# A change to a kernel

A Trainium2 kernel in raw Bass. Each change is traced through the code before it is run; then its result is given, and at the end why.

## The inputs

The reference program's inputs, by name, type and shape:

~~~text
x: float32 [12500, 128]
src: int32 [200000]
dst: int32 [200000]
edge_weight1: float32 [200000, 1]
L0_gnn_W1: float32 [256, 256]
L0_gnn_b1: float32 [256]
L0_gnn_W2: float32 [512, 128]
L0_gnn_b2: float32 [128]
L1_gnn_W_in: float32 [128, 128]
L1_gnn_b_in: float32 [128]
L1_gnn_Wq: float32 [2, 128, 128]
L1_gnn_bq: float32 [2, 128]
L1_gnn_Wk: float32 [2, 128, 128]
L1_gnn_bk: float32 [2, 128]
L1_gnn_Wv: float32 [2, 128, 128]
L1_gnn_bv: float32 [2, 128]
L1_gnn_We: float32 [2, 1, 128]
L1_gnn_Wskip: float32 [2, 128, 128]
L1_gnn_bskip: float32 [2, 128]
L1_gnn_Wbeta: float32 [2, 384, 1]
L1_gnn_bn_gamma: float32 [2, 128]
L1_gnn_bn_beta: float32 [2, 128]
~~~

## The kernel

This version passes the check below. Parts that the changes do not touch are left out, as marked.

~~~python
from contextlib import ExitStack, contextmanager
import concourse.bass as bass
from concourse import mybir
ALU = mybir.AluOpType
ACT = mybir.ActivationFunctionType
AX_X = mybir.AxisListType.X
F32 = mybir.dt.float32
I32 = mybir.dt.int32
P = 128
N = 12500
E = 200000
D = 128
HID = 256
HEADS = 4
C = D // HEADS
LAYERS = 2
EPS = 1e-5
BIG = 1e30
NB = -(-N // P)
NP = NB * P
CH = 32
GR = 4
KG = CH // GR
STEPS = -(-(-(-E // P) + NB - 1) // (P)) * P
STEPS = STEPS if STEPS % (2 * CH) == 0 else STEPS + CH
NC_ = STEPS // CH
PAIRS = NC_ // 2
SJ = STEPS // P
HALVES = ((0, SJ // 2), (SJ // 2, SJ))
RW = 3 * P + 2
GB = 7
NG = NB // GB
GN = GB * P
QW = D + HEADS
AW = HEADS * (C + 2)
MW = D + 1
RING = 2 * CH
# ... lines 38 to 45 left out
EARLY = 8
SUM_BANKS = 4
# ... lines 48 to 50 left out
class Chain:
    def __init__(self, eng, sem):
        self.eng, self.sem, self.base, self.n = eng, sem, 0, 0
    def link(self, ins):
        self.n += 1
        ins.then_inc(self.sem, 1)
        self.eng.wait_ge(self.sem, self.base + self.n)
    def mark(self, ins):
        self.n += 1
        ins.then_inc(self.sem, 1)
        return self.n
    def need(self, mark):
        self.eng.wait_ge(self.sem, self.base + mark)
# ... lines 64 to 72 left out
def room(nc, phase):
    with ExitStack() as ctx:
        def sb(name, shape, dt=F32):
            return ctx.enter_context(nc.sbuf_tensor(f"{phase}_{name}", shape, dt))
        def psum(name, shape):
            return ctx.enter_context(nc.psum_tensor(f"{phase}_{name}", shape, F32))
        sems = []
        def sem(name):
            sems.append(nc.alloc_semaphore(f"{phase}_{name}"))
            return sems[-1]
# ... lines 83 to 87 left out
def bc(ap, dim, shape):
    return ap.unsqueeze(dim).to_broadcast(shape)
def declare(nc, t, ctx):
    def dram(name, shape, dt=F32):
        return nc.dram_tensor(name, shape, dt, kind="Internal").ap()
    def sb(name, shape, dt=F32):
        return ctx.enter_context(nc.sbuf_tensor(name, shape, dt))
# ... lines 95 to 99 left out
    t.end_d = dram("last_step_group_of_block", [NB], I32)
# ... lines 101 to 105 left out
    t.h_d = dram("sage_in", [NP, D])
    t.p_d = dram("sage_hidden_projected", [NP, D])
    t.r_d = dram("sage_own_part", [NP, D])
    t.u_d = dram("sage_own_hidden", [2, P, NP])
    t.g_d = dram("sage_hidden_transposed", [2, P, NP])
    t.z_d = dram("logits_and_x", [NP, D])
# ... lines 112 to 117 stand in the diff
    t.ident = sb("identity", [P, P])
    t.minus = sb("minus_partition", [P, 1])
# ... lines 120 to 122 left out
def declare_sums(nc, t, ctx):
    t.acc = ctx.enter_context(nc.sbuf_tensor("sums", [P, NB * AW], F32))
def setup_phase(nc, t, x, edge_rows, last_dst):
    with room(nc, "setup") as (sb, psum, sem):
# ... lines 127 to 133 left out
        part = sb("part", [P, 1])
# ... lines 135 to 153 left out
        need = sb("need", [SJ, P], I32)
# ... lines 155 to 173 left out
        ps = psum("ps_turn", [P, 4, 512])
# ... lines 175 to 184 left out
        with nc.Block() as block:
            @block.sync
            def _(sp):
                with nc.allow_non_contiguous_dma("small tables"):
                    sp.dma_start(lastd[:, :], last_dst.partition_broadcast(P)).then_inc(last_in, 16)
# ... lines 190 to 212 left out
            def _(pool):
                pool.iota(t.iota[:, :], [[1, P]], 0, 0, allow_small_or_imprecise_dtypes=True).then_inc(iotas, 1)
                pool.iota(part[:, :], [[0, 1]], 0, 1, allow_small_or_imprecise_dtypes=True).then_inc(iotas, 1)
# ... lines 216 to 218 left out
                pool.iota(first[:, :], [[P, SJ]], 1 - NB, 0, allow_small_or_imprecise_dtypes=True).then_inc(iotas, 1)
# ... lines 220 to 344 left out
            def _(act):
                def copies(n):
                    for j in range(*HALVES[n]):
# ... lines 348 to 350 left out
                        act.activation(srec_i[:, P * j:P * j + P], ps[:, j % 4, RK * P:4 * P], ACT.Copy).then_inc(copied, 1)
# ... lines 352 to 376 left out
    last = NG // 2 - 1
# ... lines 378 to 459 left out
class OwnHidden:
# ... lines 461 to 465 left out
        self.hT = sb("own_hT", [P, SPAN])
# ... lines 467 to 469 left out
        self.w_in, self.turned, self.copied, self.made, self.taken = (
            sem(f"own_{k}") for k in ("w_in", "turned", "copied", "made", "taken"))
# ... lines 472 to 497 left out
    def scalar(self, act, turn):
# ... lines 499 to 510 left out
        if not (isinstance(n, int) and n == 0):
# ... lines 512 to 515 left out
            for c in range(2):
                act.activation(self.out[:, b, c, :], self.psH[:, c, :], ACT.Identity,
                               bias=self.b1s[:, c:c + 1]).then_inc(self.taken, 1)
# ... lines 519 to 524 left out
class OwnOutput:
# ... lines 526 to 532 left out
        self.ps = psum("ps_own_out", [P, 512])
        self.w_in, self.ones_ready, self.made, self.taken = (sem(f"own_{k}") for k in ("w_in", "ones_ready", "made", "taken"))
# ... lines 535 to 540 left out
    def tensor(self, pe, turn):
# ... lines 542 to 545 left out
        if not (isinstance(n, int) and n >= SPANS):
# ... lines 547 to 549 left out
            for j in range(2):
                at = self.ps[:, D * j:D * j + D]
# ... lines 552 to 575 left out
def sage_edges(nc, t, table, src_cols, tag, own, weight, bias):
    with room(nc, tag) as (sb, psum, sem):
        own = own(t, weight, bias, sb, psum, sem)
# ... lines 579 to 584 left out
        need = sb("need", [1, STEPS // EARLY], I32)
# ... lines 586 to 588 left out
        ps = psum("ps_sums", [P, SUM_BANKS * 512])
# ... lines 590 to 595 left out
        with nc.Block() as block:
# ... lines 597 to 658 left out
            def _(act):
                def release(c, k):
# ... lines 661 to 666 left out
                    act.wait_ge(sel_built, KG * c + k + 1)
                    act.sem_inc(sel_ready, 1)
                def build(c, h, k, used):
                    if used is not None:
                        act.wait_ge(sums_ready, KG * used + k + 1)
                    lo = h * CH + k * GR
                    for i in range(GR):
                        act.activation(sel[:, lo + i, :], t.iota[:, :], ACT.Abs,
                                       bias=rel[:, bass.ds(c * CH + (k * GR + i), 1)], scale=-1.0).then_inc(away_ready, 1)
# ... lines 676 to 702 left out
            def _(dve):
                chain = Chain(dve, chain_v)
                def flush(block, b):
# ... lines 706 to 708 left out
                    dve.memset(ps[:, b * 512:b * 512 + MW], 0.0).then_inc(bank_free, 1)
                own.vector(dve)
                dve.memset(msg[:, :].rearrange("p (s w) -> p s w", w=MW)[:, :, D:MW], 1.0).then_inc(ones_set, 1)
                for b in range(SUM_BANKS):
                    dve.memset(ps[:, b * 512:b * 512 + MW], 0.0).then_inc(bank_free, 1)
# ... lines 714 to 721 left out
            def _(pe):
                places = [pe.alloc_register(f"{tag}_slot{i}") for i in range(CH // 2)]
                banks = [pe.alloc_register(f"{tag}_bank{i}") for i in range(CH // 2)]
# ... lines 725 to 729 left out
                def chunk_sums(g, h):
                    c2 = g * 4 + 2 * h
                    for k in range(KG):
                        q = k // (KG // 2)
                        if k % (KG // 2) == 0:
                            at = loaded(places, slot, (c2 + q) * (CH // 2), RING - 1)
                            to = loaded(banks, bank, (c2 + q) * (CH // 2), SUM_BANKS - 1)
                        pe.wait_ge(sel_ready, g * (2 * KG) + (h * KG + k + 1))
# ... lines 738 to 754 left out
def sage_dense(nc, t, w1, w2):
    with room(nc, "sage_dense") as (sb, psum, sem):
# ... lines 757 to 766 left out
        psP = psum("ps_proj", [P, 1024])
        w_in, mean_ready, turned, copied, hid_made, both_ready, hid_ready, out_made, nbr_ready, inv_ready, chain_v = (
            sem(k) for k in ("w_in", "mean_ready", "turned", "copied", "hid_made", "both_ready", "hid_ready", "out_made",
# ... lines 770 to 773 left out
        with nc.Block() as block:
            @block.sync
            def _(sp):
# ... lines 777 to 780 left out
                sp.dma_start(w1s[:, :], w1[P:2 * P, :]).then_inc(w_in, 16)
                sp.dma_start(w2s[:, :, :], w2[HID:2 * HID, :].rearrange("(c k) o -> k c o", k=P)).then_inc(w_in, 16)
# ... lines 783 to 798 left out
            def _(dve):
                chain = Chain(dve, chain_v)
                def average(n):
# ... lines 802 to 808 left out
                    dve.tensor_tensor(mean[:, n % 2, :, :], a[:, :, 0:D], bc(iv, 2, [P, GB, D]), ALU.mult).then_inc(mean_ready, 1)
                def add_own(n):
                    dve.wait_ge(hid_made, n + 1)
                    dve.wait_ge(own_in[n % 2], 16 * (n // 2) + 16)
                    for c in range(2):
                        if n >= 1:
                            dve.wait_ge(hid_ready, 2 * n - 1 + c)
                        dve.tensor_tensor(both[:, c, :], psH[:, c, 0:GN], own[:, n % 2, c, :], ALU.add).then_inc(both_ready, 1)
# ... lines 817 to 823 left out
            def _(pe):
# ... lines 825 to 848 left out
                pe.wait_ge(w_in, 32)
# ... lines 850 to 858 left out
            def _(act):
                def copy(n):
# ... lines 861 to 863 left out
                    act.activation(aT[:, n % 2, :], psT[:, 0:GN], ACT.Copy).then_inc(copied, 1)
                def rectify(n):
# ... lines 866 to 868 left out
                    for c in range(2):
                        act.wait_ge(both_ready, 2 * n + c + 1)
                        act.activation(hid[:, n % 2, c, :], both[:, c, :], ACT.Relu).then_inc(hid_ready, 1)
                def take(n):
# ... lines 873 to 875 left out
                    act.activation(nbr[:, n % 2, :, :], psP[:, 0:GN].rearrange("p (j d) -> p j d", d=D), ACT.Copy).then_inc(nbr_ready, 1)
                copy(0)
                for n in range(NG + 1):
                    if n + 1 < NG:
                        copy(n + 1)
                    if n < NG:
                        rectify(n)
# ... lines 883 to 900 stand in the diff
    with room(nc, "output") as (sb, psum, sem):
        ws = sb("ws", [P, KVW])
        bs = sb("bs", [P, KVW])
        web = sb("web", [P, D])
        tmp = sb("tmp", [P, D])
        win = sb("win", [P, D])
        bin_ = sb("bin", [P, 1])
        y = sb("y", [P, 3, GB, D])
        e = sb("e", [P, GB, D])
        top = sb("top", [P, NB])
        down = sb("down", [P, NB])
        tot = sb("tot", [P, NB])
        lse = sb("lse", [P, NB])
        stats = sb("stats", [P, GB, 6])
        mv = sb("mv", [P, 2, GB, 2])
        var = sb("var", [P, NB])
        rstd = sb("rstd", [P, NB])
        away = sb("away", [P, NB])
        half = sb("half", [P, 2, GB])
# ... lines 920 to 926 stand in the diff
        psP = psum("ps_proj", [P, 4, 512])
        w_in, w_ready, mean_ready, y_ready, down_ready, exp_done, tot_ready, lse_ready, z_ready, var_ready = (
            sem(k) for k in ("w_in", "w_ready", "mean_ready", "y_ready", "down_ready", "exp_done", "tot_ready", "lse_ready",
                             "z_ready", "var_ready"))
        ln_ready, hn_ready, turned, copied, win_done, res_ready, proj_ready, qkv_ready, z_out, chain_v, chain_p = (
# ... lines 932 to 942 stand in the diff
            @block.sync
            def _(sp):
                def load(n):
                    if n >= 3:
                        sp.wait_ge(z_ready, n - 2)
                        sp.wait_ge(exp_done, n - 2)
# ... lines 949 to 955 stand in the diff
                load(2)
                for i in range(NG + 2):
# ... lines 958 to 960 left out
                    if i + 3 < NG:
                        load(i + 3)
# ... lines 963 to 976 stand in the diff
            def _(pool):
                chain = Chain(pool, chain_p)
                link = chain.link
                def mean(n):
                    pool.tensor_tensor(z_of(n), z_of(n), bc(per_block(t.inv, n), 2, [P, GB, D]), ALU.mult).then_inc(mean_ready, 1)
# ... lines 982 to 1004 left out
            def _(dve):
                chain = Chain(dve, chain_v)
                link = chain.link
                def logits(n):
                    dve.wait_ge(mean_ready, n + 1)
                    dve.wait_ge(r_in[n % 3], 16 * (n // 3) + 16)
# ... lines 1011 to 1014 left out
                def moments(n):
# ... lines 1016 to 1025 left out
                    link(dve.tensor_copy(bits[:, :], per_block(var, n).bitcast(I32)))
                    dve.tensor_scalar(per_block(rstd, n).bitcast(I32), bits[:, :], -0.5, ROOT_BITS,
# ... lines 1028 to 1045 stand in the diff
                    if i == 2:
                        dve.wait_ge(w_ready, 1)
                    if i < NG:
                        moments(i)
                    if i >= 2:
                        if i < NG:
                            dve.wait_ge(z_ready, i + 1)
                        for part in range(len(QUADS)):
                            take(i - 2, part)
# ... lines 1055 to 1057 left out
            def _(pe):
# ... lines 1059 to 1065 left out
                def into(n):
                    pe.wait_ge(copied, n + 1)
                    if n >= 1:
                        pe.wait_ge(res_ready, n)
                    for lo, hi in SPLIT:
                        last = pe.matmul(psW[:, lo:hi], win[:, :], hT[:, n % 2, lo:hi], start=True, stop=True)
                    last.then_inc(win_done, 1)
                def project(n, part):
# ... lines 1074 to 1084 stand in the diff
                for i in range(NG + 2):
                    if 0 <= i - 1 < NG:
# ... lines 1087 to 1096 left out
            def _(act):
                def exponentials(n, lo, hi):
# ... lines 1099 to 1101 left out
                    for j in range(lo, hi):
                        at = n * GB + j
                        last = act.activation(e[:, j, :], y[:, n % 3, j, :], ACT.Exp, bias=down[:, at:at + 1],
                                              accum_out=tot[:, at:at + 1])
                    if hi == GB:
                        last.then_inc(exp_done, 1)
                def apply(n):
# ... lines 1109 to 1111 left out
                    for j in range(GB):
                        at = n * GB + j
                        last = act.activation(hn[:, n % 2, j, :], z_of(n)[:, j, :], ACT.Relu, bias=away[:, at:at + 1],
                                              scale=rstd[:, at:at + 1])
                    last.then_inc(hn_ready, 1)
                def copy(n):
                    act.wait_ge(turned, n + 1)
                    if n >= 2:
                        act.wait_ge(win_done, n - 1)
# ... lines 1121 to 1130 stand in the diff
                    if 0 <= i - 1 < NG:
                        apply(i - 1)
# ... lines 1133 to 1142 left out
def chunk(g, half):
    return g * 2 + half, half, g
# ... lines 1145 to 1150 stand in the diff
ADDS = (0, 7, 14, 20, 26, CH)
PAIRS_OF = ((0, 4), (4, 7), (7, 10), (10, 13), (13, KP))
def conv_edges(nc, t, tag):
    with room(nc, tag) as (sb, psum, sem):
        HR = HEADS * CH
        kv = sb("kv", [P, RING, 2 * D])
# ... lines 1157 to 1185 left out
        psC = psum("ps_sums", [P, BANKS, 512])
        psM = psum("ps_small", [P, 512])
        rows = psM[0:HR, 0:P]
        psEnds = psM[0:HEADS, P:P + 2 * CH]
        psSides = psM[0:HR, 192:192 + 2 * CH]
        psFac = psM[:, 256:256 + HEADS]
        psExp = psM[:, 264:264 + HR]
# ... lines 1193 to 1198 stand in the diff
        sel_ready, selT_ready, awayT_ready, place_used, q_ready, q_used = (
            sem(k) for k in ("sel_ready", "selT_ready", "awayT_ready", "place_used", "q_ready", "q_used"))
# ... lines 1201 to 1205 left out
        def sums_of(h, step):
            w = (step % PAIR) * AW
# ... lines 1208 to 1213 stand in the diff
            @block.sync
            def _(sp):
                flat = t.place_d.rearrange("c n -> (c n)")
                steps = t.b_d.rearrange("c n -> (c n)")
                def places(c, h, g, q):
                    sp.wait_ge(place_used, 4 * c + q + 1)
                    sp.dma_start(place[:, q % 2, :], flat[bass.ds(c * (CH * P) + q * (2 * GR * P), 2 * GR * P)]
                                 .partition_broadcast(P)).then_inc(place_in[q % 2], 16)
                for g in range(PAIRS):
                    for h in range(2):
# ... lines 1224 to 1234 left out
                        sp.dma_start(stp[:, h, :, :], t.step_d[bass.ds(c * CH, CH), :].partition_broadcast(HEADS)).then_inc(wd_in[h], 16)
# ... lines 1236 to 1240 left out
            def _(pool):
                with pool.Fori(0, PAIRS) as g:
                    for h in range(2):
                        c = g * 2 + h
                        pool.wait_ge(src_in[h], 16 * g + 16)
                        for k in range(KG):
                            pool.wait_ge(sums_ready, KP * c + 2 * k + 2)
                            pool.sem_inc(go_p, 1)
                            for i in range(GR):
                                j = k * GR + i
                                pool.indirect_dma_start(
                                    kv[:, h * CH + j, :], None, t.kv_d,
                                    bass.IndirectOffsetOnAxis(ap=src[:, h, j:j + 1], axis=0)).then_inc(gathered[h * KG + k], 16)
            @block.vector
            def _(dve):
                chain = Chain(dve, chain_v)
                link, mark, need = chain.link, chain.mark, chain.need
                regs = [dve.alloc_register(f"{tag}_sumblock{i}") for i in range(CH // 2)]
                for s, n in ((scored, 2), (wd_used, 2), (blk_used, 2), (q_used, 2), (ps_used, 2)):
# ... lines 1260 to 1266 stand in the diff
                    dve.wait_ge(q_ready, KG * c + k + 1 + SELG)
                    dve.wait_ge(gathered[h * KG + k], 16 * GR * g + 16 * GR)
                    return mark(dve.tensor_tensor(keys, query(k)[:, :, :, 0:D], keys, ALU.mult))
                def score_sum(a, k):
                    c, h, g = a
                    return mark(dve.tensor_reduce(score[:, h, :, k * GR:k * GR + GR].rearrange("p h i -> p i h"),
                                                  slots(h, k)[:, :, 0:D].rearrange("p i (h c) -> p i h c", h=HEADS),
                                                  AX_X, ALU.add))
                def edge_term(a, k):
# ... lines 1276 to 1279 left out
                    dve.tensor_tensor(qwe[:, :, k * GR:k * GR + GR].rearrange("p h (b s) -> p b s h", s=2),
                                      query(k)[:, :, :, D:QW], bc(w, 3, [P, 2, 2, HEADS]), ALU.mult).then_inc(q_used, 1)
                def scores(a, k):
                    m = multiply(a, k)
                    edge_term(a, k)
                    need(m)
# ... lines 1286 to 1306 left out
                def softmax(b, fill):
# ... lines 1308 to 1310 left out
                    dve.wait_ge(q_used, KG * c + KG + 2)
# ... lines 1312 to 1314 left out
                    dve.tensor_tensor(near, near, bc(wd[:, h, 1, :], 1, [P, HEADS, CH]), ALU.add).then_inc(scored, 1)
# ... lines 1316 to 1341 left out
                    at = blocks_of(b, 0)
# ... lines 1343 to 1354 left out
                    dve.tensor_tensor(below[:, :], rows, top[:, :], ALU.subtract).then_inc(below_ready, 1)
# ... lines 1356 to 1369 left out
                def stages(a, b):
                    c, h, g = b
                    before = [None]
                    def add(step, at):
# ... lines 1374 to 1380 left out
                        acc = t.acc[:, bass.ds(at[step % (CH // 2)] * AW, AW)]
                        ins = dve.tensor_tensor(acc, acc, sums_of(h, step), ALU.add)
                        if step % PAIR < PAIR - 1:
                            before[0] = mark(ins)
# ... lines 1385 to 1389 left out
                    at = softmax(b, fill)
                    weigh(b, 0)
                    before[0] = rescaled(b, at)
                    for k in range(1, KG):
                        weigh(b, k)
                    for k in range(NEAR, KG):
# ... lines 1396 to 1399 left out
                        for step in range(lo, hi):
                            if step == CH // 2:
                                at = blocks_of(b, 1)
                            add(step, at)
# ... lines 1404 to 1411 stand in the diff
                    stages(chunk(g + 1, 1), chunk(g + 1, 0))
                stages(None, chunk(PAIRS - 1, 1))
            @block.tensor
            def _(pe):
# ... lines 1416 to 1418 left out
                def loaded():
                    return [pe.snap(r, min_val=0, max_val=NB - 1) for r in regs]
# ... lines 1421 to 1427 left out
                def queries(a, k, at):
                    c, h, g = a
                    pe.wait_ge(selT_ready, KG * c + k + 1)
                    pe.wait_ge(q_used, KG * c + k + 1)
                    for i in range(GR):
                        last = pe.matmul(psQ[:, 2 * (k % 2) + i // 2, (i % 2) * QW:(i % 2) * QW + QW],
# ... lines 1434 to 1436 left out
                def sums(b, lo, hi):
                    c, h, g = b
                    for j in range(lo, hi):
                        k = j // (GR // PAIR)
                        if j % (GR // PAIR) == 0:
                            pe.wait_ge(pv_ready, KG * c + k + 1)
                            pe.wait_ge(sel_ready, KG * c + k + 1)
# ... lines 1444 to 1448 left out
                def stages(a, b, following):
                    c, h, g = b
                    at = loaded()
                    pe.wait_ge(scored, c + 1 + 2)
                    pe.sem_inc(go_t, 1)
                    pe.transpose(rows, score[:, h, :, :].rearrange("p h t -> p (h t)"), t.ident[:, :]).then_inc(rows_ready, 1)
                    if a is not None:
                        queries(a, 1, at)
# ... lines 1457 to 1464 left out
                    if a is not None:
                        queries(a, 2, at)
# ... lines 1467 to 1472 left out
                    for k in range(NEAR, KG):
                        if a is not None:
                            if k == KG // 2:
                                at = blocks_of(a, 1)
                            queries(a, k, at)
# ... lines 1478 to 1488 stand in the diff
                    stages(chunk(g + 1, 0), chunk(g, 1), chunk(g + 1, 1))
                    stages(chunk(g + 1, 1), chunk(g + 1, 0), chunk(g + 2, 0))
# ... lines 1491 to 1494 left out
            def _(act):
                act.sem_inc(place_used, 2)
                act.sem_inc(rel_used, 2)
                def select(b, k):
# ... lines 1499 to 1502 left out
                    for i in range(GR):
                        j = k * GR + i
                        act.activation(sel[:, k % SELG, i, :], t.iota[:, :], ACT.Abs, bias=rel[:, h, j:j + 1],
                                       scale=-1.0).then_inc(away_ready, 1)
                    act.wait_ge(away_ready, CH * c + GR * k + GR)
                    act.activation(sel[:, k % SELG, :, :], sel[:, k % SELG, :, :], ACT.Relu, bias=1.0,
# ... lines 1509 to 1511 left out
                def select_turned(a, k):
# ... lines 1513 to 1516 left out
                    act.wait_ge(q_ready, KG * c + k + 1)
                    act.activation(selT[:, k % SELG, :], place[:, q % 2, (k % 2) * GR * P:(k % 2 + 1) * GR * P], ACT.Abs,
                                   bias=t.minus[:, 0:1]).then_inc(awayT_ready, 1)
                    act.wait_ge(awayT_ready, KG * c + k + 1)
# ... lines 1521 to 1556 left out
def conv_after(nc, t, layer, a, out):
    final = layer == LAYERS - 1
    with room(nc, f"after{layer}") as (sb, psum, sem):
        web = sb("web", [P, D])
# ... lines 1561 to 1565 left out
        gamma, beta, var, std, mul, shift = (sb(k, [P, 1]) for k in ("gamma", "beta", "var", "std", "mul", "shift"))
        stats = sb("stats", [P, 2 * NG, 6])
# ... lines 1568 to 1574 stand in the diff
        wide = sb("wide", [P, GB, HEADS, C])
        xrT = sb("xrT", [P, 3, GN])
        outT = sb("outT", [P, 3, GN])
        gate = sb("gate", [P, GN])
        if not final:
            ws = sb("ws", [P, KVW])
            bs = sb("bs", [P, KVW])
            pweb = sb("pweb", [P, D])
            tmp = sb("tmp", [P, D])
        ps = psum("ps", [P, 4 * 1024])
        psX, psO, psL = ps[:, 0:GN], ps[:, 1024:1024 + GN], ps[:, 2048:2048 + GN]
        psP = ps[:, 0:2048].rearrange("p (b w) -> p b w", w=512)
        full4 = [P, GB, HEADS, C]
        w_in, p_in, w_ready, p_ready, front_ready, out_ready, skip_ready, xr_ready, turned, copied = (
            sem(k) for k in ("w_in", "p_in", "w_ready", "p_ready", "front_ready", "out_ready", "skip_ready", "xr_ready",
# ... lines 1590 to 1593 left out
        rel_ready, new_ready, proj_ready, qkv_ready, back_turned, lifted, res_ready, h_out, chain_v, chain_p = (
            sem(k) for k in ("rel_ready", "new_ready", "proj_ready", "qkv_ready", "back_turned", "lifted", "res_ready",
                             "h_out", "chain_v", "chain_p"))
        h_in = [sem(f"h_in{n}") for n in range(NG)]
        x_in = [sem(f"x_in{n}") for n in range(NG if final else 0)]
        stored = [sem(f"stored{b}") for b in range(3 if final else 2)]
# ... lines 1600 to 1603 left out
        def x_of(n):
            return t.acc[:, n * GB * AW:n * GB * AW + GN]
        def skip_of(n):
            return t.qreg[:, n * GN:(n + 1) * GN].rearrange("p (j d) -> p j d", d=D)
# ... lines 1608 to 1611 left out
        with nc.Block() as block:
            @block.sync
            def _(sp):
                def load(n):
                    sp.dma_start(hT[:, columns(n)], t.hT_d[:, columns(n)]).then_inc(h_in[n], 16)
                sp.dma_start(web[:, :], a["L1_gnn_We"][layer].rearrange("a d -> (a d)").partition_broadcast(P)).then_inc(w_in, 16)
                sp.dma_start(wskip[:, :], a["L1_gnn_Wskip"][layer]).then_inc(w_in, 16)
                sp.dma_start(wbeta[:, :], a["L1_gnn_Wbeta"][layer].rearrange("(k d) a -> d (k a)", k=3),
                             allow_slow_non_contiguous=True).then_inc(w_in, 16)
                sp.dma_start(bskip[:, :], a["L1_gnn_bskip"][layer].rearrange("(d a) -> d a", a=1),
                             allow_slow_non_contiguous=True).then_inc(w_in, 16)
                load(0)
                load(1)
# ... lines 1625 to 1631 stand in the diff
                    for n in range(NG):
                        sp.dma_start(skip_of(n), rows_of(t.z_d, n)).then_inc(x_in[n], 16)
                    for n in range(NG):
                        sp.wait_ge(res_ready, n + 1)
                        sp.dma_start(rows_of(out, n), outT[:, n % 3, :].rearrange("p (j d) -> p j d", d=D)).then_inc(stored[n % 3], 16)
                else:
                    for i in range(NG + 1):
                        if i < NG:
                            sp.wait_ge(new_ready, i + 1)
                            sp.dma_start(t.hT_d[:, columns(i)], hT[:, columns(i)]).then_inc(h_out, 16)
                        if i >= 1:
                            n = i - 1
                            sp.wait_ge(qkv_ready, 4 * n + 4)
                            sp.dma_start(rows_of(t.kv_d, n), kv[:, n % 2, :, :]).then_inc(stored[n % 2], 16)
# ... lines 1646 to 1649 left out
            def _(dve):
                chain = Chain(dve, chain_v)
                link = chain.link
                def front(n):
# ... lines 1654 to 1660 left out
                    dve.tensor_tensor(made[:, n % 2, :, :, :], g[:, :, 2 * HEADS:AW].rearrange("p j (h c) -> p j h c", h=HEADS),
                                      bc(r, 3, full4), ALU.mult).then_inc(front_ready, 1)
# ... lines 1663 to 1667 left out
                def moments(n):
                    dve.wait_ge(x_ready, n + 1)
                    part = min(GN, N - n * GN) // 2
                    for k in range(2):
                        last = dve.bn_stats(stats[:, 2 * n + k, :], x_of(n)[:, k * part:(k + 1) * part])
# ... lines 1673 to 1675 left out
                dve.wait_ge(w_in, 96)
                link(dve.tensor_tensor(wcols[:, 0:1], wbeta[:, 0:1], wbeta[:, 2:3], ALU.add))
                link(dve.tensor_tensor(wcols[:, 1:2], wbeta[:, 1:2], wbeta[:, 2:3], ALU.subtract))
# ... lines 1679 to 1685 stand in the diff
                    if each(0, NG, i - 1):
                        gated(i - 1)
# ... lines 1688 to 1697 left out
                def new(n):
                    dve.wait_ge(rel_ready, n + 1)
# ... lines 1700 to 1713 stand in the diff
                    dve.wait_ge(lifted, n + 1)
                    if n >= 3:
                        dve.wait_ge(stored[n % 3], 16 * (n // 3))
                    dve.tensor_tensor(outT[:, n % 3, :], skip_of(n).rearrange("p j d -> p (j d)"),
                                      ps[:, 1024 * (n % 2):1024 * (n % 2) + GN], ALU.add).then_inc(res_ready, 1)
                new(0)
                for i in range(NG):
                    if i + 1 < NG:
                        new(i + 1)
                    if final:
                        result(i)
                    else:
                        if i == 0:
                            dve.wait_ge(p_ready, 1)
                        for part in range(len(QUADS)):
                            take(i, part)
            @block.gpsimd
            def _(pool):
# ... lines 1732 to 1743 left out
                pool.wait_ge(w_in, 96)
# ... lines 1745 to 1757 left out
            def _(pe):
                def skip(n):
# ... lines 1760 to 1762 left out
                    for lo, hi in SPLIT:
                        last = pe.matmul(psX[:, lo:hi], wskip[:, :], hT[:, n * GN + lo:n * GN + hi], start=True, stop=True)
                    last.then_inc(skip_ready, 1)
                def turn(n):
# ... lines 1767 to 1769 left out
                    for j in range(GB):
                        last = pe.transpose(psO[:, P * j:P * j + P], made[:, n % 2, j, :, :].rearrange("p h c -> p (h c)"),
# ... lines 1772 to 1781 left out
                    last.then_inc(logit_ready, 1)
                def project(n, part):
# ... lines 1784 to 1794 stand in the diff
                    if n >= 2:
                        pe.wait_ge(res_ready, n - 1)
                    for j in range(GB):
                        at = 1024 * (n % 2) + P * j
                        last = pe.transpose(ps[:, at:at + P], hT[:, n * GN + P * j:n * GN + P * j + P], t.ident[:, :])
                    last.then_inc(back_turned, 1)
                pe.wait_ge(w_in, 96)
                pe.wait_ge(w_ready, 1)
# ... lines 1803 to 1809 left out
                if not final:
                    pe.wait_ge(p_ready, 1)
                for n in range(NG):
                    if final:
# ... lines 1814 to 1818 left out
            def _(act):
                def enter(n):
# ... lines 1821 to 1823 left out
                    act.activation(xrT[:, n % 3, :], psX, ACT.Identity, bias=bskip[:, 0:1]).then_inc(xr_ready, 1)
# ... lines 1825 to 1837 left out
                act.wait_ge(w_in, 96)
                act.wait_ge(w_ready, 1)
# ... lines 1840 to 1854 left out
def lay_out(inputs):
# ... lines 1856 to 1865 left out
    rows = dst.reshape(STEPS, P)
# ... lines 1867 to 1876 left out
    a.update(x=x, edge_rows=rec, last_dst=np.ascontiguousarray(rows[:, P - 1]),
             src_cols=np.ascontiguousarray(src.reshape(STEPS, P).T))
# ... lines 1879 to 1889 left out
        for layer in range(LAYERS):
# ... lines 1891 to 1904 left out
~~~

## The check

Each version is built for the chip and then run in the instruction-level simulator with its race detector on. The run must end, and the outputs must be finite and agree with the reference within bounds. A version can fail by a data race, a semaphore race, a deadlock, NaN or inf, wrong values, a read of memory that it has not written, or a refusal by the build. The simulator fills memory that was never written with NaN and refuses most reads of bytes that still belong to an earlier tile.

## Change 1, to the kernel above

~~~diff
--- before.py
+++ after.py
@@ -112,6 +112,9 @@
     t.hT_d = dram("conv_in_transposed", [P, NP])
     t.kv_d = dram("key_value", [NP, 2 * D])
     t.qreg = sb("query_table", [P, NB * QW])
+    t.hT = t.qreg[:, NB * (QW - D):]
+    t.wq = sb("query_weights", [P, QW])
+    t.bq = sb("query_bias", [P, QW])
     t.inv = sb("inverse_degree", [P, NB])
     t.lift = sb("softmax_shift", [P, NB])
     t.iota = sb("iota_row", [P, P])
@@ -883,18 +886,18 @@
                     if n >= 1:
                         take(n - 1)
 SCALE = float(C) ** -0.5
-KVW = QW + 2 * D
+KVW = 2 * D
 QUADS = ((0, 2), (2, 4), (4, 6), (6, GB))
-def project_weights(sp, w_in, ws, bs, web, a, layer):
-    for lo, name in ((0, "q"), (QW, "k"), (QW + D, "v")):
-        sp.dma_start(ws[:, lo:lo + D], a[f"L1_gnn_W{name}"][layer]).then_inc(w_in, 16)
-        sp.dma_start(bs[:, lo:lo + D], a[f"L1_gnn_b{name}"][layer].partition_broadcast(P)).then_inc(w_in, 16)
+def project_weights(sp, t, w_in, ws, bs, web, a, layer):
+    for w, b, lo, name in ((t.wq, t.bq, 0, "q"), (ws, bs, 0, "k"), (ws, bs, D, "v")):
+        sp.dma_start(w[:, lo:lo + D], a[f"L1_gnn_W{name}"][layer]).then_inc(w_in, 16)
+        sp.dma_start(b[:, lo:lo + D], a[f"L1_gnn_b{name}"][layer].partition_broadcast(P)).then_inc(w_in, 16)
     sp.dma_start(web[:, :], a["L1_gnn_We"][layer].rearrange("a d -> (a d)").partition_broadcast(P)).then_inc(w_in, 16)
-def edge_query_weights(dve, link, ws, bs, web, tmp):
-    for w in (ws, bs):
+def edge_query_weights(dve, t, link, web, tmp):
+    for w in (t.wq, t.bq):
         link(dve.tensor_tensor(tmp[:, :], w[:, 0:D], web[:, :], ALU.mult))
         link(dve.tensor_reduce(w[:, D:QW], tmp[:, :].rearrange("p (h c) -> p h c", h=HEADS), AX_X, ALU.add))
-    return dve.tensor_scalar(bs[:, 0:QW], bs[:, 0:QW], SCALE, None, ALU.mult)
+    return dve.tensor_scalar(t.bq[:, :], t.bq[:, :], SCALE, None, ALU.mult)
 ROOT_BITS = float(0x5F3759DF)
 ROOT_STEPS = 3
 def output_project(nc, t, a):
@@ -920,7 +923,6 @@
         bits = sb("bits", [P, GB])
         hn = sb("hn", [P, 2, GB, D])
         hT = sb("hT", [P, 2, GN])
-        res = sb("res", [P, 3, GN])
         kv = sb("kv", [P, 2, GB, 2 * D])
         psT = psum("ps_turn", [P, 1024])
         psW = psum("ps_win", [P, 1024])
@@ -932,11 +934,14 @@
             sem(k) for k in ("ln_ready", "hn_ready", "turned", "copied", "win_done", "res_ready", "proj_ready", "qkv_ready",
                              "z_out", "chain_v", "chain_p"))
         kv_out = [sem(f"kv_out{b}") for b in range(2)]
-        r_in, res_out = ([sem(f"{k}{b}") for b in range(3)] for k in ("r_in", "res_out"))
+        r_in = [sem(f"r_in{b}") for b in range(3)]
+        res_out = sem("res_out")
         def z_of(n):
             return t.acc[:, n * GB * MW:(n + 1) * GB * MW].rearrange("p (j w) -> p j w", w=MW)[:, :, 0:D]
         def x_of(n):
             return t.qreg[:, n * GN:(n + 1) * GN].rearrange("p (j d) -> p j d", d=D)
+        def res_of(n):
+            return t.hT[:, n * GN:(n + 1) * GN]
         def per_block(table, n):
             return table[:, n * GB:(n + 1) * GB]
         with nc.Block() as block:
@@ -949,7 +954,7 @@
                     sp.dma_start(y[:, n % 3, :, :], block_rows(t.r_d)[:, n * GB:(n + 1) * GB, :]).then_inc(r_in[n % 3], 16)
                 load(0)
                 load(1)
-                project_weights(sp, w_in, ws, bs, web, a, 0)
+                project_weights(sp, t, w_in, ws, bs, web, a, 0)
                 sp.dma_start(win[:, :], a["L1_gnn_W_in"]).then_inc(w_in, 16)
                 sp.dma_start(bin_[:, :], a["L1_gnn_b_in"].rearrange("(k a) -> k a", a=1),
                              allow_slow_non_contiguous=True).then_inc(w_in, 16)
@@ -963,14 +968,13 @@
                     if 0 <= i - 1 < NG:
                         n = i - 1
                         sp.wait_ge(res_ready, n + 1)
-                        sp.dma_start(t.hT_d[:, n * GN:(n + 1) * GN], res[:, n % 3, :]).then_inc(res_out[n % 3], 16)
+                        sp.dma_start(t.hT_d[:, n * GN:(n + 1) * GN], res_of(n)).then_inc(res_out, 16)
                     if 0 <= i - 2 < NG:
                         n = i - 2
                         sp.wait_ge(qkv_ready, 4 * n + 4)
                         sp.dma_start(block_rows(t.kv_d)[:, n * GB:(n + 1) * GB, :], kv[:, n % 2, :, :]).then_inc(kv_out[n % 2], 16)
                 sp.wait_ge(z_out, 16 * NG)
-                for b in range(3):
-                    sp.wait_ge(res_out[b], 16 * len(range(b, NG, 3)))
+                sp.wait_ge(res_out, 16 * NG)
                 for b in range(2):
                     sp.wait_ge(kv_out[b], 16 * len(range(b, NG, 2)))
             @block.gpsimd
@@ -1028,18 +1032,15 @@
                                       ALU.mult, ALU.add).then_inc(var_ready, 1)
                 def take(n, part):
                     lo, hi = QUADS[part]
-                    ps = psP[:, 2 * (part % 2):2 * (part % 2) + hi - lo, :]
-                    rows = t.qreg[:, n * GB * QW:(n + 1) * GB * QW].rearrange("p (j w) -> p j w", w=QW)[:, lo:hi, :]
+                    rows = psP[:, part, 0:(hi - lo) * KVW].rearrange("p (j w) -> p j w", w=KVW)
                     dve.wait_ge(proj_ready, 4 * n + part + 1)
                     if part == 0 and n >= 2:
                         dve.wait_ge(kv_out[n % 2], 16 * (n // 2))
-                    dve.scalar_tensor_tensor(rows, ps[:, :, 0:QW], SCALE, bc(bs[:, 0:QW], 1, [P, hi - lo, QW]),
-                                             ALU.mult, ALU.add)
-                    dve.tensor_tensor(kv[:, n % 2, lo:hi, :], ps[:, :, QW:KVW], bc(bs[:, QW:KVW], 1, [P, hi - lo, 2 * D]),
+                    dve.tensor_tensor(kv[:, n % 2, lo:hi, :], rows, bc(bs[:, :], 1, [P, hi - lo, KVW]),
                                       ALU.add).then_inc(qkv_ready, 1)
                 logits(0)
                 dve.wait_ge(w_in, 144)
-                edge_query_weights(dve, link, ws, bs, web, tmp).then_inc(w_ready, 1)
+                edge_query_weights(dve, t, link, web, tmp).then_inc(w_ready, 1)
                 for i in range(NG + 2):
                     if i + 1 < NG:
                         logits(i + 1)
@@ -1074,11 +1075,11 @@
                     lo, hi = QUADS[part]
                     m = 4 * n + part
                     pe.wait_ge(res_ready, n + 1)
-                    if m >= 2:
-                        pe.wait_ge(qkv_ready, m - 1)
+                    if n >= 1:
+                        pe.wait_ge(qkv_ready, m - 3)
                     for j in range(lo, hi):
-                        last = pe.matmul(psP[:, 2 * (part % 2) + j - lo, 0:KVW], res[:, n % 3, P * j:P * j + P], ws[:, :],
-                                         start=True, stop=True)
+                        last = pe.matmul(psP[:, part, (j - lo) * KVW:(j - lo + 1) * KVW], res_of(n)[:, P * j:P * j + P],
+                                         ws[:, :], start=True, stop=True)
                     last.then_inc(proj_ready, 1)
                 pe.wait_ge(w_in, 144)
                 pe.wait_ge(w_ready, 1)
@@ -1121,10 +1122,7 @@
                     act.activation(hT[:, n % 2, :], psT[:, 0:GN], ACT.Copy).then_inc(copied, 1)
                 def enter(n):
                     act.wait_ge(win_done, n + 1)
-                    if n >= 3:
-                        act.wait_ge(res_out[n % 3], 16 * (n // 3))
-                        act.wait_ge(proj_ready, 4 * (n - 2))
-                    act.activation(res[:, n % 3, :], psW[:, 0:GN], ACT.Relu, bias=bin_[:, 0:1]).then_inc(res_ready, 1)
+                    act.activation(res_of(n), psW[:, 0:GN], ACT.Relu, bias=bin_[:, 0:1]).then_inc(res_ready, 1)
                 exponentials(0, 0, GB)
                 act.wait_ge(w_in, 144)
                 for i in range(NG + 1):
@@ -1145,6 +1143,11 @@
 PAIR = 2
 KP = CH // PAIR
 BANKS = 3
+OWN = 3
+FIRST_OWN = -(-CH // OWN)
+OWN_STEP = -(-(-(-NB // OWN) - FIRST_OWN) // KG)
+OWN_PARTS = [tuple(min(FIRST_OWN + i * OWN_STEP, -(-NB // OWN)) for i in (k, k + 1)) for k in range(KG)]
+assert NB * AW % KG == 0 and OWN * QW <= 512
 SELG = 4
 NEAR = 3
 DEN = D - 2 * HEADS
@@ -1193,6 +1196,7 @@
         rel_in, wd_in, blk_in, src_in, place_in = (
             [sem(f"{k}{h}") for h in range(2)] for k in ("rel_in", "wd_in", "blk_in", "src_in", "place_in"))
         gathered = [sem(f"gathered{k}") for k in range(2 * KG)]
+        own_made, own_taken = sem("own_made"), sem("own_taken")
         go_v, go_p, go_t, chain_v = (sem(k) for k in ("go_v", "go_p", "go_t", "chain_v"))
         scored, wd_used, rel_used, blk_used, away_ready = (
             sem(k) for k in ("scored", "wd_used", "rel_used", "blk_used", "away_ready"))
@@ -1208,6 +1212,9 @@
             return psC[:, (KP * h + step // PAIR) % BANKS, w:w + AW]
         def query(k):
             return psQ[:, 2 * (k % 2):2 * (k % 2) + 2, 0:2 * QW].rearrange("p b (s w) -> p b s w", s=2)
+        def own_queries(part):
+            n = min(OWN, NB - part * OWN)
+            return psC[:, part % BANKS, 0:n * QW].rearrange("p (j w) -> p j w", w=QW), n
         def slots(h, k):
             return kv[:, h * CH + k * GR:h * CH + k * GR + GR, :]
         with nc.Block() as block:
@@ -1260,7 +1267,6 @@
                     dve.sem_inc(s, n)
                 link(dve.memset(fromleft[:, :], -BIG))
                 link(dve.memset(fromright[:, :], -BIG))
-                link(dve.memset(t.acc[:, :], 0.0))
                 def multiply(a, k):
                     c, h, g = a
                     keys = slots(h, k)[:, :, 0:D].rearrange("p (b s) d -> p b s d", s=2)
@@ -1404,8 +1410,20 @@
                             if step == lo and a is not None:
                                 need(m)
                                 score_sum(a, k)
+                def take_queries(lo, hi):
+                    for part in range(lo, hi):
+                        made, n = own_queries(part)
+                        rows = t.qreg[:, part * OWN * QW:(part * OWN + n) * QW].rearrange("p (j w) -> p j w", w=QW)
+                        dve.wait_ge(own_made, part + 1)
+                        dve.scalar_tensor_tensor(rows, made, SCALE, bc(t.bq[:, :], 1, [P, n, QW]),
+                                                 ALU.mult, ALU.add).then_inc(own_taken, 1)
+                piece = NB * AW // KG
+                take_queries(0, FIRST_OWN)
                 for k in range(KG):
+                    last = dve.memset(t.acc[:, k * piece:(k + 1) * piece], 0.0)
                     scores(chunk(0, 0), k)
+                    take_queries(*OWN_PARTS[k])
+                link(last)
                 stages(chunk(0, 1), chunk(0, 0))
                 for g in range(PAIRS - 1):
                     stages(chunk(g + 1, 0), chunk(g, 1))
@@ -1478,11 +1496,24 @@
                         sums(b, *PAIRS_OF[k - NEAR])
                     if following is not None:
                         queries(following, 0, blocks_of(following, 0))
+                def make_queries(lo, hi):
+                    for part in range(lo, hi):
+                        made, n = own_queries(part)
+                        if part >= BANKS:
+                            pe.wait_ge(own_taken, part - BANKS + 1)
+                        for j in range(n):
+                            at = (part * OWN + j) * P
+                            last = pe.matmul(made[:, j, :], t.hT[:, at:at + P], t.wq[:, :], start=True, stop=True)
+                        last.then_inc(own_made, 1)
+                make_queries(0, FIRST_OWN)
                 at = blocks_of(chunk(0, 0), 0)
+                pe.wait_ge(own_taken, FIRST_OWN)
                 for k in range(KG):
                     if k == KG // 2:
                         at = blocks_of(chunk(0, 0), 1)
                     queries(chunk(0, 0), k, at)
+                    make_queries(*OWN_PARTS[k])
+                pe.wait_ge(own_taken, OWN_PARTS[-1][1])
                 queries(chunk(0, 1), 0, blocks_of(chunk(0, 1), 0))
                 stages(chunk(0, 1), chunk(0, 0), chunk(1, 0))
                 for g in range(PAIRS - 2):
@@ -1568,7 +1599,7 @@
         mv = sb("mv", [P, 2])
         rden = sb("rden", [P, 2, GB, HEADS])
         edge = sb("edge", [P, 2, GB, HEADS])
-        hT = sb("hT", [P, NP])
+        hT = sb("hT", [P, NP]) if final else t.hT
         work = sb("work", [P, 4, GN])
         made = work[:, 0:2, :].rearrange("p b (j h c) -> p b j h c", h=HEADS, c=C)
         kv = work[:, :, :].rearrange("p (b k) n -> p b (k n)", b=2).rearrange("p b (j d) -> p b j d", j=GB)
@@ -1625,7 +1656,7 @@
                 sp.dma_start(gamma[:, :], a["L1_gnn_bn_gamma"][layer].rearrange("(d a) -> d a", a=1)).then_inc(w_in, 16)
                 sp.dma_start(beta[:, :], a["L1_gnn_bn_beta"][layer].rearrange("(d a) -> d a", a=1)).then_inc(w_in, 16)
                 if not final:
-                    project_weights(sp, p_in, ws, bs, pweb, a, layer + 1)
+                    project_weights(sp, t, p_in, ws, bs, pweb, a, layer + 1)
                 for n in range(2, NG):
                     load(n)
                 if final:
@@ -1679,7 +1710,7 @@
                 dve.tensor_copy(wall[:, :, :], bc(wcols[:, :], 2, [P, 2, P])).then_inc(w_ready, 1)
                 if not final:
                     dve.wait_ge(p_in, 112)
-                    edge_query_weights(dve, link, ws, bs, pweb, tmp).then_inc(p_ready, 1)
+                    edge_query_weights(dve, t, link, pweb, tmp).then_inc(p_ready, 1)
                 for i in range(NG + 2):
                     if i + 2 < NG:
                         front(i + 2)
@@ -1700,14 +1731,11 @@
                     dve.tensor_tensor(hT[:, columns(n)], xrT[:, n % 3, :], hT[:, columns(n)], ALU.add).then_inc(new_ready, 1)
                 def take(n, part):
                     lo, hi = QUADS[part]
-                    banks = psP[:, 2 * (part % 2):2 * (part % 2) + hi - lo, :]
-                    rows = t.qreg[:, n * GB * QW:(n + 1) * GB * QW].rearrange("p (j w) -> p j w", w=QW)[:, lo:hi, :]
+                    rows = psP[:, part, 0:(hi - lo) * KVW].rearrange("p (j w) -> p j w", w=KVW)
                     dve.wait_ge(proj_ready, 4 * n + part + 1)
                     if part == 0 and n >= 2:
                         dve.wait_ge(stored[n % 2], 16 * (n // 2))
-                    dve.scalar_tensor_tensor(rows, banks[:, :, 0:QW], SCALE, bc(bs[:, 0:QW], 1, [P, hi - lo, QW]),
-                                             ALU.mult, ALU.add)
-                    dve.tensor_tensor(kv[:, n % 2, lo:hi, :], banks[:, :, QW:KVW], bc(bs[:, QW:KVW], 1, [P, hi - lo, 2 * D]),
+                    dve.tensor_tensor(kv[:, n % 2, lo:hi, :], rows, bc(bs[:, :], 1, [P, hi - lo, KVW]),
                                       ALU.add).then_inc(qkv_ready, 1)
                 def result(n):
                     dve.wait_ge(back_turned, n + 1)
@@ -1784,11 +1812,11 @@
                     lo, hi = QUADS[part]
                     m = 4 * n + part
                     pe.wait_ge(new_ready, n + 1)
-                    if m >= 2:
-                        pe.wait_ge(qkv_ready, m - 1)
+                    if n >= 1:
+                        pe.wait_ge(qkv_ready, m - 3)
                     for j in range(lo, hi):
-                        last = pe.matmul(psP[:, 2 * (part % 2) + j - lo, 0:KVW], hT[:, n * GN + P * j:n * GN + P * j + P],
-                                         ws[:, :], start=True, stop=True)
+                        last = pe.matmul(psP[:, part, (j - lo) * KVW:(j - lo + 1) * KVW],
+                                         hT[:, n * GN + P * j:n * GN + P * j + P], ws[:, :], start=True, stop=True)
                     last.then_inc(proj_ready, 1)
                 def turn_back(n):
                     pe.wait_ge(new_ready, n + 1)
~~~

### Trace

1. The diff, in order.
 - `declare`: `t.hT` becomes a view of `t.qreg` from column 392; `t.wq`, `t.bq` are new [128,132].
 - Weights: `KVW` 388 to 256; q weights go to `t.wq`/`t.bq`.
 - `output_project`: `res` becomes `res_of(n)` in `t.hT`; one `res_out`; `take`, `project` use one bank per part; `enter` loses two waits.
 - `conv_edges`: `OWN` constants, `own_made`, `own_taken`, `own_queries` in `psC`; the linked memset of `t.acc` becomes eight pieces inside the first score loop, with `link(last)` after it; `take_queries` and `make_queries` are added.
 - `conv_after`: non-final `hT` is `t.hT`; `psP` as in the output phase.

2. Sizes. NB = 98, QW = 132, so `qreg` has 12936 columns and `t.hT` has 12936 - 392 = 12544 = NP. The two new tables cost 1056 bytes per partition, while `res` (10752 bytes) and parts of `ws`, `bs` go. Space does not grow materially.

3. Weight loads. Six DMAs plus `web` make 7 x 16 = 112, the value in `dve.wait_ge(p_in, 112)`; with `win` and `bin_` they make 144, as in `w_in`. `edge_query_weights` links each write before the next reader and signals `w_ready` or `p_ready` from the last. `t.wq` and `t.bq` are fully written: columns 0:128 by DMA, 128:132 by the reduce.

4. Projection banks. Each part writes at most 2 x 256 = 512 fp32, one bank. Before reuse, `qkv_ready >= m - 3`: for n = 1, part 0, m = 4, the value is 1, the take of part 0 in block 0. For n = 13, part 3, m = 55, it is 52, the take of m = 51. Two matmuls in one bank are each a complete group; by the Trainium skill's PSUM page the start flag clears bits, not data, so the first result stays. Closed.

5. Does `res_of(n)` overwrite an x still to be read? It covers columns 392 + 896n to 392 + 896(n+1), so it reaches 392 columns into `x_of(n + 1)`. Safety needs z(n+1) to have read x before `enter(n)`. The retained `dve.wait_ge(z_ready, i + 1)` guards only DVE. The Pool order that produces z and `ln_ready` is in lines left out (982-1004), so this stays undecided.

6. Removed waits in `enter`: each `res_of(n)` is written once, so the ring waits have no object. The final `res_out` wait is 16 x 14 for 14 DMAs, a total in which partial completions do not matter. Closed.

7. Queries written over `t.hT`. Part p reads qreg columns 392 + 384p to 392 + 384(p+1) and is written to 396p to 396(p+1). The write after p = 31 ends at 12672; part 32 reads from 12680. Part 0 ends at 396 against part 1's start, 776. `own_made >= part + 1` orders the write behind all the part's matmuls. No later input is overwritten.

8. Parts: FIRST_OWN = 11, 33 parts in all, OWN_STEP = 3, giving (11,14), (14,17), ... (32,33). Bank p % 3 is reused after `own_taken >= p - 2`: part 3 waits for 1, part 32 for 30. Three blocks take 396 columns of 512. The first chunk can read up to block 31 if a step advances at most one block, and 11 parts give blocks 0 to 32. Before the next chunk PE waits for 33, and `sums` first uses `psC` after that.

9. Cycle between PE and DVE? DVE trip k needs PE's `queries` k and `make_queries` k; PE's make in trip k needs takes from trip k - 1 (part 14 needs 12, taken in trip 0). PE `queries(2)` needs `q_used` 3, which is trip 0's `edge_term` after the initial 2. No cycle.

10. The split memset. `piece` = 13328 / 8 = 1666, eight pieces cover everything. In trip k the line `last = dve.memset(...)` is issued without a chain increment, then `scores(chunk(0, 0), k)`. After the loop comes `link(last)`, where `last` is the memset of trip 7. `Chain.link` does `self.n += 1`, `ins.then_inc(self.sem, 1)`, and a wait placed here. The increment therefore sits on the trip 7 memset, ahead of `scores(..., 7)`, whereas the count is raised after it.

11. Does that disturb a wait between the two? Let the chain count be X when trip 7 begins.
 - The memset runs and raises `chain_v`: X + 1 in the semaphore, X in Python.
 - `multiply` is marked: Python gives m = X + 1, but its increment takes the semaphore to X + 2.
 - `edge_term` runs.
 - `need(m)` waits for base + X + 1, which the memset has already supplied.
 - `score_sum` then reads `slots(h, k)[:, :, 0:D]`, the key columns that `multiply` writes in place.
 
 In trips 0 to 6 the memsets carry no increment, so `need(m)` there is exact.

12. Could another line order the multiply and the sum in trip 7? `edge_term` writes `qwe` and increments `q_used`; nothing printed in `scores` waits on that. Its few left-out lines could hold another chain mark, but a wait on a later mark would be one short as well. Engine order is no substitute: the Trainium skill's VectorE page says that the drain does not make a same-engine read after write safe and that a semaphore is needed. One intervening op was measured to remove the staleness on silicon, but that adds no ordering wait for a race detector.

13. After `link(last)` the Python count and the semaphore agree again, so later waits are sound, and the memsets of `t.acc` are complete before `stages`. Only the trip 7 wait is weak.

14. `conv_after`: the non-final `hT` loads into `t.hT` after the query reads have ended, while the final layer keeps its own `hT` beside `skip_of` in `qreg`. No clash appears.

15. Weighing. The misplaced chain increment is certain on every schedule: the wait before the last score sum of the first chunk is met by the memset. Both increments come from DVE in its strict queue order, so the plain result is an unordered write and read of the key slots, a data race, more than an ambiguous semaphore. The undecided x overlap of step 5 would be of the same kind. The forecast is a data race, with a semaphore race as the nearest other report.

Verdict before the run: it fails with a data race (chance of passing: 8 in 100).

### Result

The version failed with a data race.

~~~text
RaceCondition: Single-core race (core 0)
READ(conv0_kv) without proper synchronization with prior op WRITE(conv0_kv) which is DVE instruction #1216, but this READ is only synchronized with DVE instructions through #1215.
Prior Instruction I-24930 : DVE TensorTensor wait:S[conv0_gathered7]>=64 out=[dt.float32@conv0_kv_set+7168:[[16384, 128], [256, 4], [1, 128]]] in=[dt.float32@conv0_ps_query_set+1024:[[2048, 128], [512, 2], [132, 2], [1, 128]], dt.float32@conv0_kv_set+7168:[[16384, 128], [256, 4], [1, 128]]] op=AluOpType.mult  update:S[conv0_chain_v]++1
Current Instruction I-24933 : DVE TensorReduce wait:S[conv0_chain_v]>=17 out=[dt.float32@conv0_score_set+28:[[256, 128], [1, 4], [32, 4]]] in=[dt.float32@conv0_kv_set+7168:[[16384, 128], [256, 4], [32, 4], [1, 32]]] op=AluOpType.add axis=AxisListType.X  update:S[conv0_chain_v]++1
~~~

## Trying a fix

Steps 10 and 11 found it. S[conv0_chain_v]>=17 on I-24933 counts two initial links, fourteen marks of trips 0 to 6 and the trip 7 memset; I-24930, DVE instruction #1216 behind conv0_gathered7, supplies 18. Each memset must be counted at issue.

~~~diff
--- before.py
+++ after.py
@@ -1421,8 +1421,8 @@
                 take_queries(0, FIRST_OWN)
                 for k in range(KG):
-                    last = dve.memset(t.acc[:, k * piece:(k + 1) * piece], 0.0)
+                    cleared = mark(dve.memset(t.acc[:, k * piece:(k + 1) * piece], 0.0))
                     scores(chunk(0, 0), k)
                     take_queries(*OWN_PARTS[k])
-                link(last)
+                need(cleared)
                 stages(chunk(0, 1), chunk(0, 0))
                 for g in range(PAIRS - 1):
~~~

With `mark` on every piece, count and semaphore rise together: trip 7's memset supplies 24, its multiply 25, and `need(m)` asks for 25. `need(cleared)` covers all eight pieces, since DVE completes in queue order, before `stages` adds into `t.acc`. Seven more increments change no absolute count, and space is unchanged. What remains is a later fault hidden by this stop, in `stages`, `conv_after` or the second layer; the printed waits there look sound, so passing is likely. Chance of passing: 84 in 100.

The patched version passed the check.

The run confirms that counting the memsets at issue removes the race and that no later fault shows in the check; the patched version was not run on a chip. It cures the fault and keeps the split clearing. "Each memset must be counted at issue" is too wide: trips 0 to 6 were exact without an increment, so marking only the last piece would do. `need(cleared)` adds nothing beyond trip 7's `need(m)`.

## Why change 1 failed

The deciding rule is in `Chain`: a mark is exact only if the increments reach the semaphore in the order in which Python counts them. Before the change, `link(dve.memset(t.acc[:, :], 0.0))` attached, counted and awaited its increment before the loop. The failing version was not run on a chip. The Trainium skill's VectorE page says DRAIN does not order such a read, but also that one intervening DVE op removed the staleness measured; `edge_term` supplies one, so harm is unclear.

The trace in hindsight. Step 11 decided it, with step 10 placing the increment on the trip 7 memset. Its X is 16.

Step 12 holds one false reason: that a wait on a later mark "would be one short as well" and so could not help. The next mark after the multiply would be counted as X + 2, and a wait for X + 2 is met only once the multiply has raised the semaphore. Such a wait would be short of its own instruction but would order the multiply before the read. What excludes such a line in `scores` is the message: the read is synchronized only through #1215.

Step 5 left the overlap of `res_of(n)` with `x_of(n + 1)` open on left-out Pool lines. The failing result does not settle it; the patched version keeps those lines unchanged and the simulator raised nothing there, which says nothing of a chip. Step 14's order of loads after query reads also rests on left-out phase boundaries.

To carry over. Where a helper both attaches an increment and advances a Python count, check that it is called where the instruction is issued; if counted instructions stand in between, recount the wait values of each of them.
